# A change to a kernel

A Trainium2 kernel in raw Bass. Each change is traced through the code before it is run; then its result is given, and at the end why.

## The inputs

From the reference program:

~~~python
kernel_name = 'mk_xattn_ffn_d2_seqx_r4_63d3e3'
~~~

The reference program's inputs, by name, type and shape:

~~~text
x: float32 [4, 512, 256]
ctx_1024: float32 [4, 512, 256]
mask_Bx1xSxS2_ik0: int32 [4, 1, 512, 512]
L0_xattn_W_Q: float32 [256, 256]
L0_xattn_W_K: float32 [256, 256]
L0_xattn_W_V: float32 [256, 256]
L0_xattn_W_O: float32 [256, 256]
L0_ffn_ln1_g: float32 [256]
L0_ffn_ln1_b: float32 [256]
L0_ffn_ln2_g: float32 [256]
L0_ffn_ln2_b: float32 [256]
L0_ffn_wq: float32 [256, 256]
L0_ffn_bq: float32 [256]
L0_ffn_wk: float32 [256, 256]
L0_ffn_bk: float32 [256]
L0_ffn_wv: float32 [256, 256]
L0_ffn_bv: float32 [256]
L0_ffn_wo: float32 [256, 256]
L0_ffn_bo: float32 [256]
L0_ffn_gate_w: float32 [256, 8]
L0_ffn_gate_b: float32 [8]
L0_ffn_w1: float32 [8, 256, 1024]
L0_ffn_b1: float32 [8, 1024]
L0_ffn_w2: float32 [8, 1024, 256]
L0_ffn_b2: float32 [8, 256]
L1_xattn_Wq: float32 [256, 256]
L1_xattn_bq: float32 [256]
L1_xattn_Wk: float32 [256, 256]
L1_xattn_bk: float32 [256]
L1_xattn_Wv: float32 [256, 256]
L1_xattn_bv: float32 [256]
L1_xattn_Wo: float32 [256, 256]
L1_xattn_bo: float32 [256]
L1_ffn_Wg: float32 [256, 256]
L1_ffn_bg: float32 [256]
L1_ffn_We: float32 [8, 256, 256]
L1_ffn_be: float32 [8, 256]
~~~

## The kernel

This version passes the check below. Parts that the changes do not touch are left out, as marked.

~~~python
from contextlib import ExitStack
import numpy as np
import concourse.bass as bass
from concourse import mybir
F32 = mybir.dt.float32
BF16 = mybir.dt.bfloat16
I32 = mybir.dt.int32
U32 = mybir.dt.uint32
ALU = mybir.AluOpType
ACT = mybir.ActivationFunctionType
AX = mybir.AxisListType
P = 128
B, S, D, H = 4, 512, 256, 16
# ... lines 14 to 17 left out
NG = H // HG
# ... lines 19 to 33 left out
class Signal:
    def __init__(self, sem, per, lead=0):
        self.sem, self.per, self.lead = sem, per, lead
    def at(self, i, k=0):
        return i * self.per + (self.lead + k)
# ... lines 39 to 41 left out
class Memory:
    def __init__(self, nc, ctx):
        def sb(name, shape, dt=F32):
            return ctx.enter_context(nc.sbuf_tensor(name, shape, dt))
# ... lines 46 to 106 left out
        self.ps = ctx.enter_context(nc.psum_tensor("ps", [P, 8, 512], F32))
# ... lines 108 to 110 left out
        at = [0]
# ... lines 112 to 121 left out
            kw = dict(zip(names[1:], shape[1:]))
            return v.rearrange(f"p ({' '.join(names)}) -> p {' '.join(names)}", **kw)
        self.hn = take(self.r1, T * D, [T, D])
        self.hT = take(self.r1, C * S, [C, S])
        self.cin = take(self.r1, T * D, [T, D])
        self.cT = take(self.r1, C * S, [C, S])
        self.parts = [take(self.r1, PARTS * S // 2, [PARTS, S], BF16) for _ in range(2 * C)]
        self.res = [take(self.r1, S, [S]) for _ in range(2)]
        self.junk = [take(self.r1, S // 2, [S], BF16) for _ in range(8)]
        self.mint = take(self.r1, T * S, [T, S], I32)
        self.mbS = take(self.r1, T * S // 2, [T, S], BF16)
        self.mbT = take(self.r1, T * S // 2, [T, S], BF16)
        self.w1 = self.r1[:, :].rearrange("p (c e f) -> p c e f", c=C, e=E)
        at[0] = 0
        self.we = take(self.r1, C * E * D, [C, E, D])
        self.be = take(self.r1, E * D, [E, D])
        at[0] = 0
        self.probs = take(self.r2, T * HG * S, [T, HG, S])
        self.qst = [take(self.r2, HG * S // 2, [HG, S], BF16) for _ in range(NG)]
        self.kst = [take(self.r2, HG * S // 2, [HG, S], BF16) for _ in range(NG)]
        self.v = take(self.r2, B * NG * T * GW, [B, NG, T, GW])
        self.vg = [take(self.r2, T * HG * VW, [T, HG, VW]) for _ in range(2)]
        self.ot = take(self.r2, S, [S])
        self.o = take(self.r2, T * D, [T, D])
        self.oT = take(self.r2, C * S, [C, S])
        at[0] = 0
        self.w2 = take(self.r2, FT * E * D, [FT, E, D])
        self.b2 = take(self.r2, E * D, [E, D])
        gate_from = at[0]
        self.rnT = [take(self.r2, C * S, [C, S]), self.w[0][:, 2:4, :, :].rearrange("p i c d -> p i (c d)")]
        self.rn = take(self.r2, NT * D, [B, T, D])
        logits_from = at[0]
        self.logits = take(self.r2, T * D, [T, D])
        at[0] = gate_from
        self.at_row = take(self.r2, NT * P // 2, [NT, P], BF16)
        at[0] = logits_from
        self.at_slot = take(self.r2, NT * 3 * SLOTS // 2, [NT, 3, SLOTS], BF16)
        at[0] = 0
        self.exps = take(self.r2, T * D, [T, D])
        at[0] = gate_from
        self.xg = [take(self.r2, D, [D]) for _ in range(DEPTH)]
        self.xT = [take(self.r2, C * P, [C, P]) for _ in range(2)]
        self.mid = take(self.r2, F, [F])
        self.midT = take(self.r2, FT * P, [FT, P])
        self.y = [take(self.r2, D, [D]) for _ in range(DEPTH)]
# ... lines 167 to 173 stand in the diff
        self.cols, self.rows, self.masked, self.self_block = cols, rows, masked, self_block
        self.used = []
        def sig(what, per, lead=0):
            self.used.append(stage.enter_context(nc.semaphore(f"{name}_{what}")))
            return Signal(self.used[-1], per, lead)
        self.passed = {eng: stage.enter_context(nc.semaphore(f"{name}_{eng}_passed")) for eng in ("dve", "pool")}
        self.stat = [sig(f"stat{n}", T) for n in range(norms)]
        self.aggr = [sig(f"aggr{n}", T) for n in range(norms)]
        self.scale = [sig(f"scale{n}", 2) for n in range(norms)]
        if norms == 2:
            self.first_norm = sig("first_norm", T)
        self.hn_ready = sig("hn_ready", T)
        self.hT_ps = sig("hT_ps", C)
        self.hT_ready = sig("hT_ready", C, C)
        if cross:
            self.c_loaded = sig("c_loaded", 16)
            self.cT_ps = sig("cT_ps", C, C)
            self.cT_ready = sig("cT_ready", C, C)
        self.qk_ps = sig("qk_ps", 2 * C, 2 * C)
        self.hi = sig("hi", 2 * C)
        self.r1 = sig("r1", 2 * C)
        self.midp = sig("midp", 2 * C)
        self.lo = sig("lo", 2 * C, 2 * C)
        self.stored = [sig(f"stored{n}", 16 * PARTS, 16 * PARTS) for n in range(2 * C)]
        self.v_ps = sig("v_ps", 2)
        self.v_ready = sig("v_ready", 2, 2)
        if masked:
            self.mask_loaded = sig("mask_loaded", 16)
            self.mbS_ready = sig("mbS_ready", 1)
            self.mbT_ready = sig("mbT_ready", 1)
        if fresh:
            self.preset = sig("preset", 1)
        self.stacks = [sig(f"stacks{s}", 32) for s in range(NG)]
        self.shift = [sig(f"shift{s}", 16) for s in range(NG)]
        self.s_ps = sig("s_ps", UNITS)
        self.s_max = sig("s_max", UNITS)
        self.cut = sig("cut", CUTS)
        self.m_ps = sig("m_ps", 1)
        self.m_sb = sig("m_sb", 1)
        self.st_ps = sig("st_ps", UNITS)
        self.p_exp = sig("p_exp", UNITS)
        self.vg_ready = sig("vg_ready", 1)
        self.pv = sig("pv", T, T)
        self.ot_sb = sig("ot_sb", 1, 1)
        self.ot_ps = sig("ot_ps", 1, 1)
        self.quotient = sig("quotient", QUOTIENT)
        self.oT_ps = sig("oT_ps", C)
        self.oT_sb = sig("oT_sb", C)
        self.op_ps = sig("op_ps", 2)
        self.op_used = sig("op_used", 2)
# ... lines 224 to 230 stand in the diff
def each_batch(eng, body):
    with eng.Fori(0, B - 1) as b:
        body(b, b + 1)
    body(B - 1, None)
QK = 2 * C
def of_query(n):
    return n >= C
def bias_of(a, n):
    at = a.cols["qk"] + (C if not of_query(n) else 0) + n % C
    return a.mem.cols[:, at:at + 1]
def load_stacks(sp, a, b, g):
    for dst, src in ((a.mem.qst[g], a.dram["q"]), (a.mem.kst[g], a.dram["k"])):
        rows = src[b, g * GW:(g + 1) * GW, :, :].rearrange("(h r) t n -> (r t) h n", h=HG)
        sp.dma_start(dst[0:ROWS, :, :], rows).then_inc(a.stacks[g].sem, 16)
EARLY = (0, 1, 6, 7)
EACH = 4
def early_scores(pe, a, i):
    mem = a.mem
    for v in range(EACH * i, EACH * (i + 1)):
        if v == 0:
            pe.wait_ge(a.hT_ready.sem, a.hT_ready.at(B))
            pe.wait_ge(a.stacks[0].sem, 32)
            if a.fresh:
                pe.wait_ge(a.preset.sem, NG + 4)
        if v == 2:
            pe.wait_ge(a.v_ready.sem, a.v_ready.at(B))
        if v >= len(EARLY):
            pe.wait_ge(a.s_max.sem, v - len(EARLY) + 1)
        h, t = v // T, v % T
        pe.matmul(mem.ps[:, EARLY[v % len(EARLY)], :], mem.qst[0][0:ROWS, h, t * P:(t + 1) * P],
                  mem.kst[0][0:ROWS, h, :], start=True, stop=True).then_inc(a.s_ps.sem, 1)
def early_maxima(dve, a, i):
    for v in range(EACH * i, EACH * (i + 1)):
        maximum(dve, a, 0, v, EARLY[v % len(EARLY)])
def maximum(dve, a, G, v, bank):
    mem = a.mem
    h, t = v // T, v % T
    out = mem.m[:, 0, t, h:h + 1]
    if a.masked:
        wait_alone(dve, a.s_ps.sem, a.s_ps.at(G, v + 1), a.passed["dve"])
        ins = dve.tensor_tensor_reduce(mem.junk[bank], mem.ps[:, bank, :], mem.mbS[:, t, :], 1.0, FLOOR,
                                       ALU.add, ALU.max, out)
    else:
        dve.wait_ge(a.s_ps.sem, a.s_ps.at(G, v + 1))
# ... lines 275 to 283 left out
def project_vector(dve, a):
# ... lines 285 to 302 left out
    def statistics(b):
        for t in range(T):
            if a.norms == 2:
                dve.wait_ge(a.first_norm.sem, a.first_norm.at(b, t + 1))
            src = mem.x[:, b, t, :] if a.norms == 1 else mem.hn[:, t, :]
            dve.bn_stats(mem.stats[:, t, :], src).then_inc(a.stat[last].sem, 1)
# ... lines 309 to 311 left out
    def normalise(b):
# ... lines 313 to 315 left out
        for t in range(T):
            src = mem.x[:, b, t, :] if a.norms == 1 else mem.hn[:, t, :]
            dve.tensor_scalar(mem.hn[:, t, :], src, mem.mv[:, t, 0:1], mem.rstd[:, t:t + 1],
# ... lines 319 to 367 left out
    early = B - 1
    def start():
        dve.sem_inc(a.v_ready.sem, a.v_ready.lead)
        dve.sem_inc(a.lo.sem, a.lo.lead)
        if a.x_first is not None:
            dve.wait_ge(*a.x_first)
        if a.norms == 2:
            for b in range(early):
                statistics_first(b)
            dve.wait_ge(a.aggr[0].sem, a.aggr[0].at(early))
# ... lines 378 to 381 left out
    def rest_of_batches():
        for sem, value in a.rest:
            dve.wait_ge(sem, value)
        if a.norms == 2:
            dve.wait_ge(a.aggr[1].sem, a.aggr[1].at(1))
            for b in range(early, B):
# ... lines 388 to 391 left out
def project_gpsimd(pool, a):
# ... lines 393 to 414 left out
    if a.fresh:
# ... lines 416 to 479 left out
def project_tensor(pe, a):
# ... lines 481 to 498 left out
    def body(b, ahead):
# ... lines 500 to 512 left out
        for n in range(QK):
# ... lines 514 to 517 left out
            src = mem.hT if of_query(n) else kv
            pe.wait_ge(a.lo.sem, a.lo.at(b - 1, n + 1))
            for c in range(C):
                ins = pe.matmul(ps[:, 2 + n, :], a.w[:, 0 if of_query(n) else 1, c, (n % C) * P:(n % C + 1) * P],
                                src[:, c, :], start=(c == 0), stop=(c == C - 1))
# ... lines 523 to 539 left out
def project_sync(sp, a):
    mem = a.mem
    def context(b):
        if a.cross:
            sp.wait_ge(a.cT_ps.sem, a.cT_ps.at(b))
            sp.dma_start(mem.cin[:, :, :], a.dram["ctx"][b]).then_inc(a.c_loaded.sem, 16)
    def parts(b, n):
# ... lines 547 to 550 left out
        for i, (r0, r1) in enumerate(runs):
            if of_query(n):
                src = mem.parts[n][:, 0:r1 - r0, :]
            else:
                src = mem.parts[n][:, i:i + 1, :].to_broadcast([P, r1 - r0, S])
            sp.dma_start(out[:, r0:r1, :], src).then_inc(a.stored[n].sem, 16)
    def body(b, second):
        for n in range(QK):
            if n == QK - 1 and second is not None:
                context(second)
            parts(b, n)
    def begin():
        for n in range(QK):
            sp.sem_inc(a.stored[n].sem, a.stored[n].lead)
        context(0)
    def rest_of_batches():
        context(1)
        if a.masked:
            load_mask(sp, a, 0)
        with sp.Fori(0, B - 2) as b:
            body(b, b + 2)
        for n in range(QK):
            sp.wait_ge(a.stored[n].sem, a.stored[n].at(1))
        load_stacks(sp, a, 0, 0)
        load_stacks(sp, a, 0, 1)
        body(B - 2, None)
        body(B - 1, None)
    return begin, rest_of_batches
UNITS = T * HG
ROUND = NG * UNITS
LEAD = UNITS + 13
CUTS = 4
QUOTIENT, STEPS = 3, 3
DEEP = 3
ST, SB = 0, DEEP
OB = 2 * DEEP
MISC = OB + 1
NEXT_STAGE = (3, 5)
LAST_TURN, LAST_OUT = (2, 5), (3, 4)
LATE = 2
M_STEP, TURN_STEP = 7, 12
OUT_TURNS = (3, 5)
OUT_TILES = ((2, 2), (2, 3), (3, 2), (3, 3))
def before(b, n):
    n -= DEEP
    if n < 0:
        b = b - 1
        n = max(m for m in range(ROUND) if m % DEEP == (n + DEEP) % DEEP)
    return NG * b + n // UNITS, n % UNITS
def led(G, g, u):
    n = LEAD + u
    more = n // UNITS
# ... lines 603 to 609 stand in the diff
        sp.wait_ge(a.m_sb.sem, a.m_sb.at(G, 1))
        sp.dma_start(mem.qst[g][ROWS:KROWS, :, :], mem.mT[:, :]).then_inc(a.shift[g].sem, 16)
    def body(b, first, last):
        for g in range(NG):
            G = NG * b + g
            ahead = (b, g + 2) if g < 2 else (b + 1, g - 2)
            if not (last and g >= 2):
                if not (first and g < 2):
                    sp.wait_ge(a.st_ps.sem, a.st_ps.at(G - 1))
                load_stacks(sp, a, *ahead)
            if a.self_block and g == OUT_TILES[-1][0] and not first:
                store(b - 1)
            if not (last and g == NG - 1):
                shift(*((b, g + 1) if g < NG - 1 else (b + 1, 0)))
            if a.masked and g == 0 and not last:
                sp.wait_ge(a.mbS_ready.sem, a.mbS_ready.at(b, 1))
                load_mask(sp, a, b + 1)
            if meanwhile is not None:
                meanwhile(sp, b, g)
    def store(b):
        for k in range(2):
            sp.wait_ge(a.acc_ready.sem, a.acc_ready.at(b, k + 1))
            sp.dma_start(a.dram["acc"][b, :, 2 * k:2 * k + 2, :], mem.total_x[:, 2 * k:2 * k + 2, :])\
              .then_inc(a.acc_stored.sem, 16)
    if a.self_block:
        sp.sem_inc(a.acc_stored.sem, a.acc_stored.lead)
    for n in range(2 * C):
        sp.wait_ge(a.stored[n].sem, a.stored[n].at(B))
    shift(0, 0)
    body(0, True, False)
# ... lines 640 to 648 stand in the diff
        G = NG * b + g
        if not (type(b) is int and G < 2):
            wait_alone(pool, a.pv.sem, a.pv.at(G - 1), a.passed["pool"])
        pool.tensor_copy(mem.vg[g % 2][:, :, :, 0:DK],
                         mem.v[:, b, g, :, :].rearrange("p t (h d) -> p t h d", h=HG)).then_inc(a.vg_ready.sem, 1)
    pool.wait_ge(a.v_ready.sem, a.v_ready.at(B))
    for g in range(NG):
        gather(0, g)
    with pool.Fori(1, B) as b:
        for g in range(NG):
            gather(b, g)
def attend_scalar(act, a, meanwhile):
    mem = a.mem
    ps = mem.ps
    def exps(b, g, u):
        G = NG * b + g
        act.wait_ge(a.st_ps.sem, a.st_ps.at(G, u + 1))
        if u % HG == 0:
            act.wait_ge(a.pv.sem, a.pv.at(G - 1, u // HG + 1))
        act.activation(mem.probs[:, u // HG, u % HG, :], ps[:, ST + (UNITS * g + u) % DEEP, :], ACT.Exp,
                       scale=SCALE).then_inc(a.p_exp.sem, 1)
    def out_copy(G):
        act.wait_ge(a.pv.sem, a.pv.at(G, T))
        act.wait_ge(a.ot_ps.sem, a.ot_ps.at(G))
        act.activation(mem.ot, ps[:, OB, :], ACT.Copy).then_inc(a.ot_sb.sem, 1)
    def maxima(G, used=None):
        act.wait_ge(a.m_ps.sem, a.m_ps.at(G, 1))
        if used is not None:
            b, g = used
            act.wait_ge(a.shift[g].sem, a.shift[g].at(b, 16))
        act.activation(mem.mT[:, :], ps[0:PARTS * HG, MISC, 0:S // 2].bitcast(BF16), ACT.Copy)\
           .then_inc(a.m_sb.sem, 1)
    def oT_copy(b, c, bank=MISC):
        act.wait_ge(a.oT_ps.sem, a.oT_ps.at(b, c + 1))
        act.activation(mem.oT[:, c, :], ps[:, bank, :], ACT.Copy).then_inc(a.oT_sb.sem, 1)
    def body(b, first, last):
        for g in range(NG):
            G = NG * b + g
            for u in range(UNITS):
                exps(b, g, u)
                if g == 1 and not first and u in OUT_TURNS:
                    oT_copy(b - 1, OUT_TURNS.index(u))
                if u == LATE and not (first and g == 0):
                    out_copy(G - 1)
                if u == M_STEP and not (last and g == NG - 1):
# ... lines 694 to 701 left out
    meanwhile()
    for c in range(C):
        oT_copy(B - 1, c, LAST_TURN[c])
def attend_tensor(pe, a, meanwhile):
# ... lines 706 to 734 left out
    def products(G, g, kt):
# ... lines 736 to 742 left out
        ins.then_inc(a.pv.sem, 1)
# ... lines 744 to 803 left out
    pe.sem_inc(a.pv.sem, a.pv.lead)
# ... lines 805 to 819 left out
    meanwhile()
# ... lines 821 to 825 left out
def attend_vector(dve, a, meanwhile, beside=None):
# ... lines 827 to 853 left out
    def residual(b, k, bank=MISC):
# ... lines 855 to 858 left out
        if not a.self_block:
# ... lines 860 to 862 left out
            if row is not None:
                dve.wait_ge(a.op_used.sem, a.op_used.at(b, k + 1))
                dve.tensor_tensor(x, x, row, ALU.add).then_inc(a.x_done.sem, 1)
# ... lines 866 to 877 left out
        dve.wait_ge(a.acc_stored.sem, a.acc_stored.at(b))
        dve.tensor_tensor(y, x, u, ALU.add).then_inc(a.acc_ready.sem, 1)
        wait_alone(dve, a.acc_ready.sem, a.acc_ready.at(b, k + 1), a.passed["dve"])
        dve.tensor_copy(x, u).then_inc(a.step.sem, 1)
    def mask_for_scores(b):
        if type(b) is not int or b:
            wait_alone(dve, a.st_ps.sem, a.st_ps.at(NG * b), a.passed["dve"])
        dve.tensor_copy(mem.mbT[:, :, :], mem.mbS[:, :, :]).then_inc(a.mbT_ready.sem, 1)
    def body(b, first, last):
        for g in range(NG):
            G = NG * b + g
            if a.masked and g == 0 and not first:
                mask_for_scores(b)
            for u in range(UNITS):
                unit = led(G, g, u)
                if unit is not None:
                    led_group, s, v = unit
                    if a.masked and (s, v) == (0, 0):
                        mask_for_maxima(dve, a, b + 1)
                    maximum(dve, a, led_group, v, led_bank(UNITS * g + u))
                    if v == UNITS - 1:
                        split(led_group)
                if u == TURN_STEP + 1 and not (first and g == 0):
                    normalise(G - 1, b if g else b - 1, (g - 1) % NG, first)
                if not first and (g, u - 1) in OUT_TILES[1::2]:
                    residual(b - 1, OUT_TILES[1::2].index((g, u - 1)))
                if last and (g, u) == NEXT_STAGE:
                    meanwhile()
    if a.masked:
        mask_for_scores(0)
    split(0)
    for v in range(LEAD - UNITS):
        maximum(dve, a, 1, v, led_bank(UNITS - LEAD + v))
    body(0, True, False)
    with dve.Fori(1, B - 1) as b:
        body(b, False, False)
    body(B - 1, False, True)
    normalise(B * NG - 1, B - 1, NG - 1, False)
    if beside is not None:
        dve.wait_ge(a.oT_ps.sem, a.oT_ps.at(B))
        beside()
    for k in range(2):
        residual(B - 1, k, LAST_OUT[k])
    dve.wait_ge(a.x_done.sem, a.x_done.at(B))
CHOICE = 2 * T + 2
DEPTH = 6
# ... lines 924 to 934 stand in the diff
            return Signal(self.used[-1], per, lead)
        self.passed = {eng: stage.enter_context(nc.semaphore(f"{name}_{eng}_passed")) for eng in ("dve", "pool")}
        self.stat = sig("stat", T)
        self.aggr = sig("aggr", T)
        self.scale = sig("scale", 2)
        self.rn_ready = sig("rn_ready", 1)
        self.rn_stored = sig("rn_stored", 16)
        self.rnT_ps = sig("rnT_ps", C, C)
        self.rnT_ready = sig("rnT_ready", C, C)
        self.g_ps = sig("g_ps", 2)
        self.logit = sig("logit", 2, 2)
        self.choice = sig("choice", CHOICE)
        if hidden is None:
            self.ntop = sig("ntop", 1)
            self.exps = sig("exps", T, T)
        self.route = sig("route", 1)
        self.onehot = sig("onehot", 1)
        self.counts = sig("counts", 1)
        self.placed = sig("placed", 1)
        self.tokens = sig("tokens", 1)
        self.experts = sig("experts", 1)
        self.routed = sig("routed", 1)
        leads = [16 * earlier * len(range(j, SLOTS, DEPTH)) for j in range(DEPTH)]
        self.gathered = [Signal(gathered[j], 16, leads[j]) for j in range(DEPTH)]
        self.stored = [Signal(scattered[j], 16) for j in range(DEPTH)] if hidden is not None else \
            [sig(f"stored{j}", 16) for j in range(DEPTH)]
        self.tx_ps = sig("tx_ps", 1)
        self.xT_ready = sig("xT_ready", 1, 2)
        self.h_ps = sig("h_ps", 2)
        self.mid_ready = sig("mid_ready", 2, 2)
        self.tm_ps = sig("tm_ps", 2, 2)
        self.midT_ready = sig("midT_ready", 2, 2)
        self.y_ps = sig("y_ps", 1, 2)
        self.y_sum = sig("y_sum", 1, 2)
        if hidden is None:
            self.y_ready = sig("y_ready", 1)
        if hidden is not None:
            self.acc_loaded = sig("acc_loaded", 16)
        self.fetched = [Signal(sem, 16 * T) for sem in fetched] if fetched else [sig(f"fetched{b}", 16) for b in range(B)]
        self.x_ready = sig("x_ready", 1)
        if hidden is None:
            self.out_stored = sig("out_stored", 16)
def gate_vector(dve, m):
    mem = m.mem
    ps = mem.ps
# ... lines 980 to 993 left out
    def body(b):
        if m.hidden is None:
# ... lines 996 to 1004 left out
        if m.hidden is None:
# ... lines 1006 to 1014 left out
    early = B - 1
    def start():
        dve.sem_inc(m.logit.sem, m.logit.lead)
        for b in range(early):
# ... lines 1019 to 1021 left out
    def between():
        for b in range(1, early):
            normalise(b)
    def rest_of_batches():
        for b in range(early, B):
            statistics(b)
        body(0)
        for b in range(early, B):
# ... lines 1030 to 1040 left out
def gate_scalar(act, m):
    mem = m.mem
    ps = mem.ps
    def turned(b):
        for c in range(C):
            act.wait_ge(m.rnT_ps.sem, m.rnT_ps.at(b, c + 1))
            if b == 1 and c == 0:
                act.wait_ge(m.x_done.sem, m.x_done.at(B))
# ... lines 1049 to 1057 left out
    def body(b):
        if b + 1 < B:
            turned(b + 1)
        if m.hidden is None:
# ... lines 1062 to 1065 left out
    def begin():
        act.sem_inc(m.rnT_ready.sem, m.rnT_ready.lead)
        if m.hidden is None:
# ... lines 1069 to 1104 left out
def route_vector(dve, m):
# ... lines 1106 to 1108 left out
    def then(ins):
        done[0] += 1
        ins.then_inc(m.route.sem, 1)
        dve.wait_ge(m.route.sem, done[0])
# ... lines 1113 to 1124 left out
    if m.hidden is None:
# ... lines 1126 to 1128 left out
    then(dve.tensor_scalar(mem.total[:, :], total, 1.0 / P, None, ALU.mult))
    then(dve.tensor_tensor(mem.under[:, :, :], along(mem.total[:, :], NT), across(mem.count[:, 0:NT], E), ALU.is_gt))
    then(dve.tensor_reduce(mem.need[:, :], mem.under[:, :, :], AX.X, ALU.add))
    then(dve.tensor_tensor(mem.needs[:, :, :], mem.upto[:, :, :], across(mem.need[:, :], E), ALU.mult))
    then(dve.tensor_reduce(mem.end[:, :], mem.needs[:, :, :], AX.X, ALU.add))
    then(dve.tensor_tensor(mem.start[:, :], mem.end[:, :], mem.need[:, :], ALU.subtract))
    then(dve.scalar_tensor_tensor(mem.place[:, :, :], across(mem.start[:, :], NT), float(P), rank, ALU.mult, ALU.add))
    then(dve.tensor_tensor(mem.place[:, :, :], mem.place[:, :, :], mem.onehot[:, :, :], ALU.mult))
    then(dve.tensor_reduce(mem.pos[:, :], mem.place[:, :, :], AX.X, ALU.add))
    then(dve.tensor_copy(mem.pos_u[:, :], mem.pos[:, :]))
    then(dve.tensor_scalar(mem.row_u[:, :], mem.pos_u[:, :], P - 1, None, ALU.bitwise_and))
    then(dve.tensor_copy(mem.row_f[:, :], mem.row_u[:, :]))
    then(dve.tensor_tensor(mem.pos[:, :], mem.pos[:, :], mem.row_f[:, :], ALU.subtract))
    dve.tensor_tensor(mem.at_row[:, :, :], along(mem.row_f[:, :], P), across(mem.count[:, 0:P], NT), ALU.is_equal)
    then(dve.tensor_tensor(mem.at_slot[:, :, 2, :], along(mem.pos[:, :], SLOTS), across(mem.first_row[:, :], NT),
# ... lines 1144 to 1147 left out
    then(dve.tensor_tensor(mem.more[:, :, :], along(mem.count[:, 0:SLOTS], E), across(mem.end[:, :], SLOTS),
                           ALU.is_ge))
    then(dve.tensor_reduce(mem.slot_f[:, :], mem.more[:, :, :], AX.X, ALU.add))
# ... lines 1151 to 1153 left out
    then(dve.tensor_scalar(mem.token_f[:, :], tile, float(P), None, ALU.mult))
    then(dve.tensor_tensor(mem.token_f[:, :], number, mem.token_f[:, :], ALU.add))
    dve.tensor_copy(mem.source[:, :], mem.token_f[:, :]).then_inc(m.routed.sem, 1)
    if m.hidden is None:
        return
    then(dve.tensor_scalar(mem.filled[:, :], filled, -float(ABSENT), float(ABSENT), ALU.mult, ALU.add))
    then(dve.tensor_tensor(mem.filled[:, :], mem.filled[:, :], mem.token_f[:, :], ALU.add))
# ... lines 1161 to 1195 left out
def expert_gpsimd(pool, m, done=()):
    mem = m.mem
    def gather(s):
        if s >= DEPTH:
            pool.wait_ge(m.tx_ps.sem, m.tx_ps.at(s - DEPTH, 1))
        pool.indirect_dma_start(mem.xg[s % DEPTH], None, m.dram["rows"],
                                bass.IndirectOffsetOnAxis(ap=mem.source[:, s:s + 1], axis=0))\
            .then_inc(m.gathered[s % DEPTH].sem, 16)
# ... lines 1204 to 1208 left out
        for sem in (*stage.used, *stage.passed.values()):
            pool.sem_clear(sem)
    if m.hidden is None:
# ... lines 1212 to 1214 left out
        for t in range(NT):
            pool.indirect_dma_start(mem.yg[:, t, :], None, m.dram["slots"],
                                    bass.IndirectOffsetOnAxis(ap=mem.pos_u[:, t:t + 1], axis=0))\
                .then_inc(m.fetched[t // T].sem, 16)
# ... lines 1219 to 1227 left out
def expert_scalar(act, m):
# ... lines 1229 to 1233 left out
    def turned(s, j):
        act.wait_ge(m.tx_ps.sem, m.tx_ps.at(s, 1))
        act.wait_ge(m.y_ps.sem, m.y_ps.at(s - 1))
        if m.hidden is None:
# ... lines 1238 to 1245 left out
    def hidden(s):
# ... lines 1247 to 1255 left out
    def body(s, j, i):
        if m.hidden is not None:
            hidden(s)
        if follows(s, 2):
            turned(s + 2, j + 2)
        if m.hidden is None:
# ... lines 1262 to 1266 left out
def expert_vector(dve, m):
# ... lines 1268 to 1272 left out
    def hidden(s):
# ... lines 1274 to 1287 left out
    def body(s, j, i):
        if m.hidden is not None and follows(s, 1):
            hidden(s + 1)
        out(s, j, i)
    if m.hidden is not None:
        hidden(0)
    each_slot(dve, body)
TX, UP, TM, DOWN = (0, 6), (1, 2), (3, 4), (5, 7)
def expert_tensor(pe, m):
# ... lines 1297 to 1301 left out
    pe.wait_ge(m.routed.sem, 2 if m.hidden is not None else 1)
    def turn_in(s, j, i):
        pe.wait_ge(m.gathered[j].sem, m.gathered[j].at(i, 16))
# ... lines 1305 to 1319 left out
            if f % 4 == 0:
                pe.wait_ge(m.mid_ready.sem, m.mid_ready.at(s, f // 4 + 1))
            ins = pe.transpose(ps[:, TM[f // 4], (f % 4) * P:(f % 4 + 1) * P], mem.mid[:, f * P:(f + 1) * P],
                               mem.ident[:, :])
            if f % 4 == 3:
                ins.then_inc(m.tm_ps.sem, 1)
    def down(s, j, e):
        pe.wait_ge(m.y_sum.sem, m.y_sum.at(s - 1))
        if m.hidden is None:
            pe.wait_ge(m.xT_ready.sem, m.xT_ready.at(s, 1))
            for c in range(C):
                w = mem.we[:, c, bass.ds(e, 1), :].rearrange("p e d -> p (e d)")
                ins = pe.matmul(ps[:, DOWN[j % 2], 0:D], mem.xT[j % 2][:, c, :], w, start=(c == 0), stop=(c == C - 1))
        else:
            for f in range(FT):
                if f % 4 == 0:
                    pe.wait_ge(m.midT_ready.sem, m.midT_ready.at(s, f // 4 + 1))
                w = mem.w2[:, f, bass.ds(e, 1), :].rearrange("p e d -> p (e d)")
                ins = pe.matmul(ps[:, DOWN[j % 2], 0:D], mem.midT[:, f, :], w, start=(f == 0), stop=(f == FT - 1))
        ins.then_inc(m.y_ps.sem, 1)
    held = {}
    def expert(s, j):
        if j not in held:
            held[j] = expert_of(pe, m, s)
        return held[j]
    def body(s, j, i):
        if j == 0:
            held.clear()
        ahead = 0
        if m.hidden is not None:
            ahead = 1
            if follows(s, 1):
                expert(s + 1, j + 1)
            turn_mid(s)
            if follows(s, 1):
                up(s + 1, j + 1, expert(s + 1, j + 1))
        down(s, j, expert(s, j))
        if j < DEPTH - 1 and follows(s, ahead + 1):
            expert(s + ahead + 1, j + ahead + 1)
        if follows(s, 2):
            turn_in(s + 2, (j + 2) % DEPTH, i + (j + 2) // DEPTH)
    turn_in(0, 0, 0)
    turn_in(1, 1, 0)
    pe.wait_ge(*m.weights)
    if m.hidden is not None:
# ... lines 1365 to 1384 stand in the diff
        for b in range(B):
            sp.dma_start(mem.x[:, b, :, :], m.dram["acc"][b]).then_inc(m.acc_loaded.sem, 16)
    if meanwhile is not None:
        sp.wait_ge(m.h_ps.sem, m.h_ps.at(SLOTS))
        meanwhile()
    if m.hidden is not None:
        all_stored(sp, m)
        y = m.dram["y"].rearrange("(b t p) d -> b p t d", b=B, t=T)
        for b in range(B):
            sp.dma_start(mem.yg[:, b * T:(b + 1) * T, :], y[b]).then_inc(m.fetched[b].sem, 16)
    else:
        def store(s, j, i):
            sp.wait_ge(m.y_ready.sem, m.y_ready.at(s, 1))
            sp.dma_start(m.dram["slots"][bass.ds(s * P, P), :], mem.y[j]).then_inc(m.stored[j].sem, 16)
        each_slot(sp, store)
    if out is not None:
        for b in range(B):
            sp.wait_ge(m.x_ready.sem, b + 1)
            sp.dma_start(out[b].rearrange("(t p) d -> p t d", p=P), mem.x[:, b, :, :]).then_inc(m.out_stored.sem, 16)
        sp.wait_ge(m.out_stored.sem, 16 * B)
def combine_vector(dve, m, between=()):
    mem = m.mem
    if m.hidden is not None:
        dve.wait_ge(m.acc_loaded.sem, 16 * B)
    for b in range(B):
        dve.wait_ge(m.fetched[b].sem, m.fetched[b].at(1))
        if m.hidden is not None:
            ins = dve.tensor_tensor(mem.x[:, b, :, :], mem.x[:, b, :, :], mem.yg[:, b * T:(b + 1) * T, :], ALU.add)
        else:
            for t in range(T):
                ins = dve.scalar_tensor_tensor(mem.x[:, b, t, :], mem.yg[:, b * T + t, :], mem.prob[:, b, t:t + 1],
                                               mem.x[:, b, t, :], ALU.mult, ALU.add)
        ins.then_inc(m.x_ready.sem, 1)
        if b < len(between):
            if b == 0:
                dve.wait_ge(m.x_ready.sem, 1)
            between[b]()
WA, WB, WC = 0, 1, 0
def program(nc, x, ctx_in, mask, wa, wb, wc, cols, rows, b1c, b2, gate0, w1, w2, gate1, we, be, out):
    dram = {
        "ctx": ctx_in.rearrange("b (t p) d -> b p t d", p=P),
        "mask": mask.rearrange("b o (t p) k -> b p (o t) k", p=P),
        "q": nc.dram_tensor("q_parts", (B, D, TERMS, S), BF16, kind="Internal").ap(),
        "k": nc.dram_tensor("k_parts", (B, D, TERMS, S), BF16, kind="Internal").ap(),
        "acc": nc.dram_tensor("residual", (B, P, T, D), F32, kind="Internal").ap(),
        "rows": nc.dram_tensor("token_rows", (NT * P, D), F32, kind="Internal").ap(),
        "slots": nc.dram_tensor("slot_rows", (SLOTS * P, D), F32, kind="Internal").ap(),
        "y": nc.dram_tensor("expert_rows", (NT * P, D), F32, kind="Internal").ap(),
# ... lines 1433 to 1440 stand in the diff
        tokens = [(mem.x[:, b, :, :], x[b].rearrange("(t p) d -> p t d", p=P)) for b in range(B)]
        first = [(mem.rows[:, :, :], rows[0]), (mem.b1c[:, :], b1c), (mem.w[WB][:, :, :, :], wb),
                 (mem.gate[:, :, 0:E], gate0)]
        second = [(mem.w[WC][:, :, :, :], wc), (mem.gate[:, :, :], gate1), (mem.rows[:, :, :], rows[1])]
        def load_first(sp):
            sp.dma_start(mem.cols[:, :], cols).then_inc(weights_a, 16)
            sp.dma_start(mem.w[WA][:, :, :, :], wa).then_inc(weights_a, 16)
        def load_tokens(sp):
            for b in range(1, B):
                sp.dma_start(*tokens[b]).then_inc(x_rest, 16)
        def constants(pool):
            pool.memset(mem.neghalf[:, :], -0.5).then_inc(setup, 1)
            pool.memset(mem.ident[:, :], 0.0).then_inc(setup, 1)
            pool.memset(mem.identb[:, :], 0.0).then_inc(setup, 1)
            pool.memset(mem.ones[:, :], 1.0).then_inc(setup, 1)
            pool.memset(mem.tri[:, :], 1.0).then_inc(setup, 1)
            pool.iota(mem.count_i[:, :], [[1, P]], base=0, channel_multiplier=0).then_inc(setup, 1)
            pool.iota(mem.number_i[:, :], [[1, 1]], base=0, channel_multiplier=1).then_inc(setup, 1)
            pool.wait_ge(setup, 7)
            for eye in (mem.ident, mem.identb):
                pool.affine_select(out=eye[:, :], in_=eye[:, :], compare_op=ALU.not_equal, fill=1.0, base=0,
                                   pattern=[[-1, P]], channel_multiplier=1).then_inc(setup, 1)
            pool.affine_select(out=mem.tri[:, :], in_=mem.tri[:, :], compare_op=ALU.is_gt, fill=0.0, base=0,
                               pattern=[[1, P]], channel_multiplier=-1).then_inc(setup, 1)
            pool.tensor_copy(mem.count[:, :], mem.count_i[:, :]).then_inc(setup, 1)
            pool.tensor_copy(mem.number[:, :], mem.number_i[:, :]).then_inc(setup, 1)
        def other_loads(sp, b, g):
            if type(b) is int and b == 0:
                dst, src = first[g]
                sp.dma_start(dst, src).then_inc(loaded, 16)
        def first_weights(sp, b, g):
            G = NG * b + g
            sp.dma_start(mem.w1.rearrange("p c e f -> p (c e) f")[:, G, :],
                         w1.rearrange("p c e f -> p (c e) f")[:, G, :]).then_inc(weights[0], 16)
        def all_weights(sp, b, g):
            G = NG * b + g
            sp.dma_start(mem.we.rearrange("p c e d -> p (c e) d")[:, G, :],
                         we.rearrange("p c e d -> p (c e) d")[:, G, :]).then_inc(weights[1], 16)
            if type(b) is int and b == 0:
                some = slice(g * E // NG, (g + 1) * E // NG)
                sp.dma_start(mem.be[:, some, :], be[:, some, :]).then_inc(weights[1], 16)
        pieces = [(mem.b2, b2)] + [(mem.w2[:, f, :, :], w2[:, f, :, :]) for f in range(FT)]
        layer0, layer1 = (loaded, 16 * len(first)), (loaded, 16 * (len(first) + len(second)))
        with ExitStack() as again:
# ... lines 1485 to 1497 stand in the diff
                sp.dma_start(*tokens[0]).then_inc(x_first, 16)
                begin, rest = project_sync(sp, xa0)
                begin()
                load_first(sp)
                load_tokens(sp)
                rest()
                attend_sync(sp, xa0, other_loads)
# ... lines 1505 to 1511 stand in the diff
                attend_sync(sp, xa1, all_weights)
                combine_sync(sp, me1, out, loaded, ())
            @block.gpsimd
            def _(pool):
                constants(pool)
                project_gpsimd(pool, xa0)
                attend_gpsimd(pool, xa0)
                project_gpsimd(pool, sa0)
                attend_gpsimd(pool, sa0)
                gate_gpsimd(pool, me0)
                expert_gpsimd(pool, me0, (xa0, sa0))
                project_gpsimd(pool, xa1)
                attend_gpsimd(pool, xa1)
                gate_gpsimd(pool, me1)
                expert_gpsimd(pool, me1)
            @block.scalar
            def _(act):
                begin, rest = project_scalar(act, xa0)
                begin()
                act.wait_ge(weights_a, 32)
                rest()
                begin, rest = project_scalar(act, sa0)
                attend_scalar(act, xa0, begin)
                rest()
                begin, rest = gate_scalar(act, me0)
                attend_scalar(act, sa0, begin)
                rest()
                expert_scalar(act, me0)
                begin, rest = project_scalar(act, xa1)
                begin()
                rest()
                begin, rest = gate_scalar(act, me1)
                attend_scalar(act, xa1, begin)
                rest()
                expert_scalar(act, me1)
            @block.vector
            def _(dve):
                def last_values(a):
                    dve.wait_ge(a.vg_ready.sem, a.vg_ready.at(B * NG))
                start, begin, rest = project_vector(dve, xa0)
                start()
                begin()
                rest()
                start, begin, rest = project_vector(dve, sa0)
                attend_vector(dve, xa0, lambda: (start(), begin()))
                rest()
                start, begin, between, rest = gate_vector(dve, me0)
                attend_vector(dve, sa0, lambda: (start(), last_values(sa0), begin()), between)
                rest()
                route_vector(dve, me0)
                expert_vector(dve, me0)
                start, begin, rest = project_vector(dve, xa1)
                combine_vector(dve, me0, (start, begin))
                rest()
                start, begin, between, rest = gate_vector(dve, me1)
                attend_vector(dve, xa1, lambda: (start(), last_values(xa1), begin()), between)
# ... lines 1568 to 1572 left out
            def _(pe):
                pe.wait_ge(setup, 12)
                begin, rest = project_tensor(pe, xa0)
                begin()
                pe.wait_ge(weights_a, 32)
                rest()
                begin, rest = project_tensor(pe, sa0)
                attend_tensor(pe, xa0, begin)
                pe.wait_ge(*layer0)
                rest()
                begin, rest = gate_tensor(pe, me0)
                attend_tensor(pe, sa0, begin)
                rest()
                route_tensor(pe, me0)
                expert_tensor(pe, me0)
                begin, rest = project_tensor(pe, xa1)
# ... lines 1589 to 1592 left out
                attend_tensor(pe, xa1, begin)
# ... lines 1594 to 1596 left out
def kernel(**inputs):
# ... lines 1598 to 1602 left out
    def weights(names, turned):
# ... lines 1604 to 1610 left out
    arrays = {
        "x": a["x"], "ctx": a["ctx_1024"], "mask": a["mask_Bx1xSxS2_ik0"],
        "wa": weights(["L0_xattn_W_Q", "L0_xattn_W_K", "L0_xattn_W_V", "L0_xattn_W_O"], True),
        "wb": weights([f0 + "wq", f0 + "wk", f0 + "wv", f0 + "wo"], False),
        "wc": weights([x1 + "Wq", x1 + "Wk", x1 + "Wv", x1 + "Wo"], True),
# ... lines 1616 to 1637 left out
~~~

## The check

Each version is built for the chip and then run in the instruction-level simulator with its race detector on. The run must end, and the outputs must be finite and agree with the reference within bounds. A version can fail by a data race, a semaphore race, a deadlock, NaN or inf, wrong values, a read of memory that it has not written, or a refusal by the build. The simulator fills memory that was never written with NaN and refuses most reads of bytes that still belong to an earlier tile.

## Change 1, to the kernel above

~~~diff
--- before.py
+++ after.py
@@ -167,7 +167,7 @@
         self.yg = self.r2[:, 0:NT * D].rearrange("p (t d) -> p t d", t=NT)
 class Attention:
     def __init__(self, nc, stage, mem, dram, name, w, cross, norms, affine, cols, rows, masked, self_block,
-                 fresh, rest, x_first=None):
+                 fresh, rest, x_first=None, acc_stored=None):
         self.fresh, self.rest, self.x_first = fresh, rest, x_first
         self.mem, self.dram, self.name = mem, dram, name
         self.w, self.cross, self.norms, self.affine = mem.w[w], cross, norms, affine
@@ -224,7 +224,7 @@
         if self_block:
             self.step = sig("step", 2 * STEPS)
             self.acc_ready = sig("acc_ready", 2)
-            self.acc_stored = sig("acc_stored", 32, 32)
+            self.acc_stored = Signal(acc_stored, 32, 32)
             self.x_done = self.step
         else:
             self.x_done = self.op_used if rows is None else sig("x_done", 2)
@@ -603,7 +603,7 @@
     return (G + more, (g + more) % NG, n % UNITS) if type(G) is not int or G + more < B * NG else None
 def led_bank(n):
     return SB + n % ROUND % DEEP
-def attend_sync(sp, a, meanwhile):
+def attend_sync(sp, a, meanwhile, then=None):
     mem = a.mem
     def shift(b, g):
         G = NG * b + g
@@ -640,9 +640,10 @@
     with sp.Fori(1, B - 1) as b:
         body(b, False, False)
     body(B - 1, False, True)
+    if then is not None:
+        then()
     if a.self_block:
         store(B - 1)
-        sp.wait_ge(a.acc_stored.sem, a.acc_stored.at(B))
 def attend_gpsimd(pool, a):
     mem = a.mem
     def gather(b, g):
@@ -924,11 +925,11 @@
 ABSENT = 2 * NT * P
 class Mixture:
     def __init__(self, nc, stage, mem, dram, name, affine, gate_width, row, hidden, b2, weights, loads,
-                 x_done, space, gathered, earlier, scattered=None, fetched=None):
+                 x_done, space, acc_stored, gathered, earlier, scattered=None, fetched=None):
         self.mem, self.dram, self.name, self.affine = mem, dram, name, affine
         self.width, self.row, self.hidden, self.b2 = gate_width, row, hidden, b2
         self.weights, self.loads = weights, loads
-        self.space, self.x_done = space, x_done
+        self.space, self.x_done, self.acc_stored = space, x_done, acc_stored
         self.used = []
         def sig(what, per, lead=0):
             self.used.append(stage.enter_context(nc.semaphore(f"{name}_{what}")))
@@ -1365,20 +1366,19 @@
         up(0, 0, expert_of(pe, m, 0))
     each_slot(pe, body)
     pe.wait_ge(m.y_sum.sem, m.y_sum.at(SLOTS))
+def last_weights(sp, m):
+    sp.wait_ge(*m.space)
+    for dst, src in m.loads:
+        sp.dma_start(dst, src).then_inc(m.weights[0], 16)
 def combine_sync(sp, m, out, loaded, next_loads, meanwhile=None):
     mem = m.mem
-    early = len(m.loads) // (B + 1)
     rows = m.dram["rows"].rearrange("(b t p) d -> b p t d", b=B, t=T)
     for b in range(B):
-        for dst, src in m.loads[b * early:(b + 1) * early]:
-            if b == 0:
-                sp.wait_ge(*m.space)
-            sp.dma_start(dst, src).then_inc(m.weights[0], 16)
         sp.wait_ge(m.rn_ready.sem, m.rn_ready.at(b, 1))
         sp.dma_start(rows[b], mem.rn[:, b, :, :]).then_inc(m.rn_stored.sem, 16)
-    for dst, src in m.loads[B * early:]:
-        sp.dma_start(dst, src).then_inc(m.weights[0], 16)
     sp.wait_ge(m.y_sum.sem, m.y_sum.at(DEPTH))
+    if m.hidden is not None:
+        sp.wait_ge(m.acc_stored.sem, m.acc_stored.at(B))
     for dst, src in next_loads:
         sp.dma_start(dst, src).then_inc(loaded, 16)
     if m.hidden is not None:
@@ -1433,8 +1433,8 @@
     }
     with ExitStack() as ctx:
         mem = Memory(nc, ctx)
-        x_first, x_rest, weights_a, loaded, setup = (ctx.enter_context(nc.semaphore(n)) for n in (
-            "x_first", "x_rest", "weights_a", "loaded", "setup"))
+        x_first, x_rest, weights_a, loaded, setup, acc_stored = (ctx.enter_context(nc.semaphore(n)) for n in (
+            "x_first", "x_rest", "weights_a", "loaded", "setup", "acc_stored"))
         weights = [ctx.enter_context(nc.semaphore(f"weights{i}")) for i in range(2)]
         gathered, scattered, fetched = ([ctx.enter_context(nc.semaphore(f"{what}{j}")) for j in range(n)] for what, n in (
             ("gathered", DEPTH), ("scattered", DEPTH), ("me1_fetched", B)))
@@ -1485,13 +1485,13 @@
             xa0 = Attention(nc, again, mem, dram, "xa0", WA, True, 1, None, {"qk": 0}, None, True, False, True,
                             ((x_rest, 16 * (B - 1)), (weights_a, 32)), (x_first, 16))
             sa0 = Attention(nc, again, mem, dram, "sa0", WB, False, 2, 12, {"qk": 4}, 0, False, True, False,
-                            (layer0,))
+                            (layer0,), acc_stored=acc_stored)
             me0 = Mixture(nc, ctx, mem, dram, "me0", 16, E, 4, F, mem.b2,
                           (weights[0], 16 * (C * E + len(pieces))), pieces,
-                          sa0.x_done, (sa0.pv.sem, sa0.pv.at(B * NG)), gathered, 0, scattered=scattered)
+                          sa0.x_done, (sa0.pv.sem, sa0.pv.at(B * NG)), sa0.acc_stored, gathered, 0, scattered=scattered)
         xa1 = Attention(nc, ctx, mem, dram, "xa1", WC, True, 1, None, {"qk": 8}, 2, False, False, True, (layer1,))
         me1 = Mixture(nc, ctx, mem, dram, "me1", None, D, 4, None, mem.be, (weights[1], 16 * (C * E + NG)), (),
-                      xa1.x_done, None, gathered, 1, fetched=fetched)
+                      xa1.x_done, None, None, gathered, 1, fetched=fetched)
         with nc.Block() as block:
             @block.sync
             def _(sp):
@@ -1505,7 +1505,7 @@
                 begin, rest = project_sync(sp, sa0)
                 begin()
                 rest()
-                attend_sync(sp, sa0, first_weights)
+                attend_sync(sp, sa0, first_weights, lambda: last_weights(sp, me0))
                 begin, rest = project_sync(sp, xa1)
                 combine_sync(sp, me0, None, loaded, second, begin)
                 rest()
~~~

### Trace

**Step 1, the hunks in order.**
- `Attention.__init__` gains `acc_stored=None`.
- With `self_block`, `self.acc_stored` becomes `Signal(acc_stored, 32, 32)`. It leaves `self.used`.
- `attend_sync` gains `then=None`.
- After `body(B - 1, False, True)`, `then()` runs before `store(B - 1)`. The wait `a.acc_stored.at(B)` goes.
- `Mixture` takes `acc_stored` between `space` and `gathered`.
- The new `last_weights` waits on `m.space` and issues every DMA in `m.loads` (`b2`, `w2`) with `weights[0]`. `combine_sync` loses those DMAs and, when `hidden` is set, waits on `acc_stored` before `next_loads`.
- `program` allocates `acc_stored` in `ctx`, then passes it to `sa0` and, through `sa0.acc_stored`, to `me0`.
- `me1` gets an extra `None`.
- The SP block passes `lambda: last_weights(sp, me0)`.

**Step 2, arguments.** In `sa0`'s positional list, `False, True, False` are `masked`, `self_block`, `fresh`, so `sa0` alone has `self_block`, and it receives the handle. `xa0` and `xa1` have it False and never touch the `None`. In `me0` the order is `sa0.x_done`, the space pair, `sa0.acc_stored`, `gathered`, `0`, which matches the new signature. In `me1` it is `xa1.x_done, None, None, gathered, 1`, also a match. `me1` has `hidden` None, so `m.acc_stored.at(B)` is not evaluated there. `last_weights` is a module function, and `me0` exists before the block is traced.

**Step 3, values of `acc_stored`.** `sp.sem_inc(a.acc_stored.sem, a.acc_stored.lead)` gives 32. Each `store(b)` issues two DMAs of 16. DVE's `residual(b, k)` waits for `at(b)` = 32 + 32b: 32 for b=0, 64 for b=1, 128 for b=3. Store 0 runs in `body(1)` and store 2 in `body(3)`, both at g=3, so 128 is reached before `then()`. The moved wait wants `at(4)` = 160 = 32 + 4·32, the full total. Store b's increments follow `acc_ready` of b, which DVE raises only after waiting for `at(b)`, so later increments cannot fill an earlier threshold. The DMA page says only the full count shows that data landed, and 160 needs all eight DMAs complete.

**Step 4, can the SP wait in `then()` hang?** `sp.wait_ge(*m.space)` waits for `sa0.pv` ≥ 16·4 + 4 = 68. The PE adds lead 4 and then 4 per group over 16 groups, so 68 is the last value. Does PE's last product need anything that SP issues afterwards? After `then()` SP issues only `store(3)` and the row stores. Stacks, shifts and store 2 were issued inside `body(3)`. The last body's `residual(2, k)` needs `acc_stored.at(2)` = 96, from stores 0 and 1. `residual(3, k)` comes after the loop and needs 128. Neither needs store 3. DVE's `meanwhile()` at (3, 5) runs the gate's `start`, `last_values` and `begin`; the printed lines show a wait on `vg_ready`, which pool raises. Some gate and PE lines are left out, but the loads formerly waited on the same `pv` value before the first row store, so row stores already lay behind it. The genuinely new dependency is store 3 behind `pv`, and the one printed consumer of store 3 is the 160 wait. No cycle shows.

**Step 5, do the earlier loads overwrite live bytes?** Formerly the loads also came after store 3 had landed, hence after `acc_ready` of batch 3; now only `pv` = 68 orders them. The extents in `r2`, in floats, from T=4, HG=4, S=512, NG=4, D=256, GW=64:
- `probs` 8192, so 0–8192.
- `qst` 4·1024, to 12288, and `kst` 4·1024, to 16384.
- `v` 4·4·4·64 = 4096, to 20480. Then `vg`, `ot`, `o` and `oT`, all above 20480.
- `w2`: FT=8 (two groups of four in `TM`), E=8 (C·E = 16 pieces for 16 values of G): 16384, so 0–16384. `b2` 2048, to 18432.

So the DMAs touch `probs`, the stacks and batches 0 and 1 of `v`. What the final residual needs late, `ot`, `o` and `oT`, lies above 18432 and is untouched. `probs` is written by ACT and announced by `p_exp`, then read by the products. Stacks are read by score matmuls that precede the last product on PE, and the TensorE page states that matmuls start and complete in program order. Stack and shift DMAs write what those matmuls consume; PE's exact waits for them sit in omitted lines. Pool reads `v` and raises `vg_ready` before the groups' products. The gate's `rnT[0]`, `rn`, `logits`, `at_row` and `at_slot` begin at `gate_from` = 18432 or later. There is no overlap with the new early writes.

**Step 6, store 3 left in flight longer.** Its source is `mem.total_x`, declared in omitted lines. Who could rewrite it before the moved wait? Printed writers of a possible alias are `next_loads` (`mem.w[0]`, `gate`, `rows`) and the reload of `mem.x`; both come after the 160 wait on SP. `total_x` is not among the views carved from `r1` and `r2` in the printed lines. The destination is `dram["acc"]`, read next by `sp.dma_start(mem.x[:, b, :, :], m.dram["acc"][b])`, issued after that same wait. The DMA page says such a read must wait on the first DMA's semaphore, and it does. DVE's following `tensor_copy(x, u)` writes `x`, not the store's source. An alias with `rnT[1]` (`w[0][:, 2:4]`) cannot be excluded from an unseen declaration, but nothing printed shows one.

**Step 7, clears and reuse.** `pool.sem_clear` runs over `stage.used` for `xa0` and `sa0`. Had `acc_stored` stayed there, SP's wait, now after `y_sum.at(DEPTH)`, could meet the clear. It was taken out of `used` and lives in `ctx`, so it is neither cleared nor handed to `xa1` or `me1`. SP's remaining waits on clearable semaphores are `pv` in `last_weights` and `acc_ready` in `store(3)`. Both precede the row stores on SP, and the token gather needs those rows; the exact pool wait is in lines left out. The order on SP is the same as before for `acc_ready`. Peak semaphore count does not grow while `again` is open (one moved between stacks), and the later phase, with only `me0`, `xa1` and `me1`, has room for its semaphores.

**Step 8, `weights[0]`.** `first_weights` gives 16 DMAs and `pieces` has 1 + 8 = 9. The wait is 16·(16 + 9) = 400. Before, the 9 came as four singles and a remainder of five; now all come from `last_weights`, once each. `wait_ge(*m.weights)` takes only the full total. `combine_sync` for `me1` had `()` loads and loses nothing.

**Step 9, forecast.** The riskiest access is store 3's read of `total_x` staying in flight through the gate and routing. `sp.wait_ge(m.acc_stored.sem, m.acc_stored.at(B))`, ahead of `next_loads` and the `acc` reload, closes it for every printed writer. The early weight writes are closed by `pv` = 68 and by ranges that end at 18432. No certain fault was met; the residual doubt is `total_x`'s unseen placement. The version is expected to pass.

Verdict before the run: it passes the check (chance of passing: 88 in 100).

### Result

The version passed the check.

## Why change 1 passed

A near version deadlocked:

~~~text
DeadlockException: Deadlock detected!
simulate(): machine quiescent with 5 timeline(s) still parked — deadlock:
  The program has branches, so an instruction said to be still to come may never run.
  Core 0: SP is stuck at I-588 (DMACopy, kernel.py:1383): sa0_acc_stored (Sem222) is 0 and must be >= 160. Everything found on this core that adds to it has run; SP I-577 (DMACopy, kernel.py:632) is the last in program order.
  Core 0: PL is stuck at I-1532 (EventSemaphore, just before kernel.py:403): xa1_aggr0 (Sem219) is 0 and must be >= 4. DVE I-9008 (BNStatsAggregate, kernel.py:311) would add 1, but comes 9 instructions after I-8997, where DVE is stuck; 7 more instructions would add to it.
[cut]
~~~

From that version to this one:

~~~diff
--- before.py
+++ after.py
@@ -168,5 +168,5 @@
 class Attention:
     def __init__(self, nc, stage, mem, dram, name, w, cross, norms, affine, cols, rows, masked, self_block,
-                 fresh, rest, x_first=None):
+                 fresh, rest, x_first=None, acc_stored=None):
         self.fresh, self.rest, self.x_first = fresh, rest, x_first
         self.mem, self.dram, self.name = mem, dram, name
@@ -225,5 +225,5 @@
             self.step = sig("step", 2 * STEPS)
             self.acc_ready = sig("acc_ready", 2)
-            self.acc_stored = sig("acc_stored", 32, 32)
+            self.acc_stored = Signal(acc_stored, 32, 32)
             self.x_done = self.step
         else:
@@ -1434,6 +1434,6 @@
     with ExitStack() as ctx:
         mem = Memory(nc, ctx)
-        x_first, x_rest, weights_a, loaded, setup = (ctx.enter_context(nc.semaphore(n)) for n in (
-            "x_first", "x_rest", "weights_a", "loaded", "setup"))
+        x_first, x_rest, weights_a, loaded, setup, acc_stored = (ctx.enter_context(nc.semaphore(n)) for n in (
+            "x_first", "x_rest", "weights_a", "loaded", "setup", "acc_stored"))
         weights = [ctx.enter_context(nc.semaphore(f"weights{i}")) for i in range(2)]
         gathered, scattered, fetched = ([ctx.enter_context(nc.semaphore(f"{what}{j}")) for j in range(n)] for what, n in (
@@ -1486,5 +1486,5 @@
                             ((x_rest, 16 * (B - 1)), (weights_a, 32)), (x_first, 16))
             sa0 = Attention(nc, again, mem, dram, "sa0", WB, False, 2, 12, {"qk": 4}, 0, False, True, False,
-                            (layer0,))
+                            (layer0,), acc_stored=acc_stored)
             me0 = Mixture(nc, ctx, mem, dram, "me0", 16, E, 4, F, mem.b2,
                           (weights[0], 16 * (C * E + len(pieces))), pieces,
~~~

The change moves SP's last wait on `acc_stored` from the end of `attend_sync` to behind `m.y_sum.at(DEPTH)` in `combine_sync`. By then Pool may have run `for sem in (*stage.used, *stage.passed.values()): pool.sem_clear(sem)`, called with `(xa0, sa0)`. In the near version the semaphore was still made by `sig("acc_stored", 32, 32)`, so it stood in `self.used` and was cleared. Its message shows the result: `sa0_acc_stored` is 0, must be at least 160, and everything that adds to it has run. A count that only rises would stand at 32 + 4·32 = 160, so the clear took it. Pool's wait on `xa1_aggr0` shows it already in the next layer; DVE's own wait is cut from the message, but it likely follows from SP, since `combine_vector` waits for `acc_loaded`, which SP's loads raise only after the 160 wait.

In this version `Signal(acc_stored, 32, 32)` wraps a handle entered on `ctx`. It is not in `used`, so no clear reaches it, and it outlives `again`, so its number is not handed to `xa1`. The 160 stays until SP asks. In the kernel before the change, the wait stood in `attend_sync`, ahead of the row stores that the gathers need (likely what ordered it before the clear; Pool's exact wait is left out).

The rule comes from the code and the message: a wait for a count raised before a clear of its semaphore must precede that clear.

On a chip. No chip run of this version is shown, and a pass in the simulator leaves that open.

The trace in hindsight. The forecast was right. Step 7 decided it: had the semaphore stayed in `used`, the later wait "could meet the clear", which the near version's run confirms. The recounts hold: 32 + 4·32 = 160, 16·4 + 4 = 68, 16·(16 + 9) = 400, `w2` and `b2` ending at 18432. Two sentences say too much. In step 3, 128 is not known to be reached before `then()`: SP has only issued the DMAs of store 2 by then and does not wait for them. In step 4, SP issues more after `then()` than store 3 and the row stores: `next_loads`, the reload of `mem.x` and later DMAs follow, all behind `m.y_sum.at(DEPTH)`.

Steps 4 and 5 rested partly on left-out PE and gate waits, and step 6 on the unseen placement of `total_x`; the pass shows no conflict there in the simulator. In step 7, the claim that the later phase has room for its semaphores was made without a count; the build shows only that there were enough.

To carry over. When a wait moves later in a kernel that clears a stage's semaphores for reuse, check whether the clear can come before the new place, and whether the semaphore is still in the cleared list or allocated on a context that outlives the stage.
